# A change to a kernel

A Trainium2 kernel in raw Bass. Each change is traced through the code before it is run; then its result is given, and at the end why.

## The inputs

From the reference program:

~~~python
kernel_name = 'mk_prb_d1_jaxref_r4_5b9f2b'
~~~

The reference program's inputs, by name, type and shape:

~~~text
L0_attn_hidden_states: float32 [2, 4096, 256]
L0_attn_Wq: float32 [256, 256]
L0_attn_bq: float32 [256]
L0_attn_Wk: float32 [256, 256]
L0_attn_bk: float32 [256]
L0_attn_Wv: float32 [256, 256]
L0_attn_bv: float32 [256]
L0_attn_Wo: float32 [256, 256]
L0_attn_bo: float32 [256]
L0_ffn_Wg: float32 [8, 256, 256]
L0_ffn_Wu: float32 [8, 256, 256]
L0_ffn_Wd: float32 [8, 256, 256]
L0_ffn_Wr: float32 [256, 8]
L0_ffn_temperature: float32 [1]
~~~

## The kernel

This version passes the check below. Parts that the changes do not touch are left out, as marked.

~~~python
import concourse.bass as bass
from concourse import mybir
from contextlib import ExitStack
F32 = mybir.dt.float32
BF16 = mybir.dt.bfloat16
F32R = mybir.dt.float32r
ALU = mybir.AluOpType
ACT = mybir.ActivationFunctionType
AX = mybir.AxisListType
P = 128
B, S, D = 2, 4096, 256
H, HD = 16, 16
E, FI = 8, 256
TOK = B * S
KC = D // P
GT = 512
NG = TOK // GT
GPB = S // GT
TPG = GT // P
NT = TOK // P
HEADS = B * H
KB = S // P
QH = S // 2
QSUB = QH // GT
QT = QH // P
MAXW = 1024
MAXU = S // MAXW
UNITS = QT * MAXU
AHEAD = 16
SUPERS = 2 * B * H
TERMS = 3 * HD
ROWSM = TERMS + 2
VC = 32
PRING = 16
STB = 3
SLOTS = KB * QSUB + 1
ROWS_AT = 26
DIVIDE_AT = 14
SCALE = HD ** -0.5
EPS = 1e-5
CENTER, LOWER, UPPER = 0.36787944117144233, 0.5 - 0.28768207245178085, 0.5
TINY = 1e-8
DMA = 16
def tools(nc, ctx):
    def sb(name, shape, dt):
        return ctx.enter_context(nc.sbuf_tensor(name, shape, dt))
    def pb(name, shape, dt):
        return ctx.enter_context(nc.psum_tensor(name, shape, dt))
    def sem(name):
        return ctx.enter_context(nc.semaphore(name))
    return sb, pb, sem
def wait_alone(engine, sem, value, passed):
    engine.wait_ge(sem, value)
    engine.sem_inc(passed, 1)
def product(nc, out, lhs, rhs, low_low=False):
    terms = [(a, b) for k in range(len(lhs)) for a, b in ((0, 0), (0, 1), (1, 0)) + (((1, 1),) if low_low else ())]
    terms = [(k, a, b) for k in range(len(lhs)) for a, b in terms[:len(terms) // len(lhs)]]
    for n, (k, a, b) in enumerate(terms):
        last = nc.tensor.matmul(out, lhs[k][a], rhs[k][b], start=(n == 0), stop=(n == len(terms) - 1))
    return last
def setup_phase(nc, a, c):
    with ExitStack() as ctx:
        sb, pb, sem = tools(nc, ctx)
# ... lines 64 to 80 left out
        def _(sp):
            for n, name in enumerate(("Wq", "Wk", "Wv", "Wo")):
                sp.dma_start(wnat[:, n, :, :], a[name].rearrange("(c p) i -> p c i", p=P)).then_inc(s_w, DMA)
            sp.dma_start(bq[:, :], a["bq"].rearrange("(c p) -> p c", p=P), allow_slow_non_contiguous=True).then_inc(s_small, DMA)
            sp.dma_start(c.bk[:, :], a["bk"].rearrange("(c p) -> p c", p=P), allow_slow_non_contiguous=True).then_inc(s_small, DMA)
            sp.dma_start(c.bv[:, :], a["bv"].partition_broadcast(P)).then_inc(s_small, DMA)
            sp.dma_start(c.bo[:, :], a["bo"].partition_broadcast(P)).then_inc(s_small, DMA)
            sp.dma_start(temp[:, :], a["temperature"].partition_broadcast(P)).then_inc(s_small, DMA)
            sp.dma_start(wr[:, :, :], a["Wr"].rearrange("(c p) e -> p c e", p=P)).then_inc(s_small, DMA)
            for n, name in enumerate(("Wg", "Wu", "Wd")):
                sp.dma_start(raw[n][:, :, :, :], a[name].rearrange("e (c p) i -> p e c i", p=P)).then_inc(s_raw[n], DMA)
        @block.gpsimd
        def _(pool):
            nc.gpsimd.memset(c.ident[:, :], 0.0).then_inc(s_zero, 1)
            nc.gpsimd.memset(c.before[:, :, :], 1.0).then_inc(s_zero, 1)
            pool.wait_ge(s_zero, 2)
            nc.gpsimd.affine_select(out=c.ident[:, :], in_=c.ident[:, :], compare_op=ALU.not_equal, fill=1.0,
                                    base=0, pattern=[[-1, P]], channel_multiplier=1).then_inc(s_id, 1)
            nc.gpsimd.affine_select(out=c.before[:, :, :], in_=c.before[:, :, :], compare_op=ALU.is_gt, fill=0.0,
                                    base=0, pattern=[[1, E], [-1, E]], channel_multiplier=0).then_inc(s_id, 1)
            pool.wait_ge(s_ehigh, 3 * 2)
            nc.gpsimd.tensor_tensor(c.experts[1][:, 2, E - 2:, :, :], raw[2][:, E - 2:, :, :], c.experts[0][:, 2, E - 2:, :, :], ALU.subtract).then_inc(s_id, 1)
        @block.tensor
        def _(pe):
            pe.wait_ge(s_id, 1)
            pe.wait_ge(s_w, 4 * DMA)
            for n in range(4):
                for i in range(KC):
                    u = KC * n + i
                    if u >= 2:
                        pe.wait_ge(s_low, u - 1)
                    for o in range(KC):
                        last = nc.tensor.transpose(psT[u % 2][:, o * P:(o + 1) * P], wnat[:, n, o, i * P:(i + 1) * P], c.ident[:, :])
                    last.then_inc(s_t, 1)
        @block.scalar
        def _(act):
            for u in range(4 * KC):
                act.wait_ge(s_t, u + 1)
                nc.scalar.activation(c.wT[u // KC][0][:, u % KC, :], psT[u % 2][:, 0:D], ACT.Identity,
                                     scale=SCALE if u < KC else 1.0).then_inc(s_high, 1)
            for n in range(3):
                act.wait_ge(s_raw[n], DMA)
                for e0 in (0, E // 2):
                    nc.scalar.activation(c.experts[0][:, n, e0:e0 + E // 2, :, :], raw[n][:, e0:e0 + E // 2, :, :], ACT.Identity).then_inc(s_ehigh, 1)
        @block.vector
        def _(dve):
            for n in range(4):
                for i in range(KC):
                    u = KC * n + i
                    dve.wait_ge(s_high, u + 1)
                    nc.vector.scalar_tensor_tensor(out=c.wT[n][1][:, i, :], in0=psT[u % 2][:, 0:D], scalar=SCALE if n == 0 else 1.0,
                                                   in1=c.wT[n][0][:, i, :].bitcast(F32), op0=ALU.mult, op1=ALU.subtract).then_inc(s_low, 1)
            dve.wait_ge(s_id, 1)
            nc.vector.memset(c.eps[:, :], EPS).then_inc(s_const, 1)
            dve.wait_ge(s_small, 6 * DMA)
            nc.vector.tensor_scalar(c.bqs[:, :], bq[:, :], SCALE, None, ALU.mult).then_inc(s_const, 1)
            nc.vector.reciprocal(c.rtemp[:, :], temp[:, :]).then_inc(s_const, 1)
            nc.vector.tensor_copy(c.wr[0][:, :, :], wr[:, :, :]).then_inc(s_const, 1)
            dve.wait_ge(s_const, 4)
            nc.vector.tensor_tensor(c.wr[1][:, :, :], wr[:, :, :], c.wr[0][:, :, :], ALU.subtract).then_inc(s_const, 1)
            for n in range(3):
                for half, e0 in enumerate((0, E // 2)):
                    e1 = E - 2 if n == 2 and e0 else e0 + E // 2
                    dve.wait_ge(s_ehigh, 2 * n + half + 1)
                    nc.vector.tensor_tensor(c.experts[1][:, n, e0:e1, :, :], raw[n][:, e0:e1, :, :], c.experts[0][:, n, e0:e1, :, :],
                                            ALU.subtract).then_inc(s_const, 1)
MISC = (("x", 0), ("x", 1), ("route", 0), ("q", 0), ("q", 1), ("k", 0), ("k", 1), ("v", 0), ("v", 1))
MISC_AFTER = {1: (0, 1), 2: (2,), 3: (3, 4), 5: (5, 6), 7: (7, 8)}
SPLITS = 2 * KC
LINKS = 25
def token_phase(nc, a, c):
    with ExitStack() as ctx:
        sb, pb, sem = tools(nc, ctx)
# ... lines 154 to 196 left out
        passed = sem("passed")
        block = ctx.enter_context(nc.Block())
        def rolled(engine, before, body):
            before()
            with engine.Fori(0, NG // 2 - 1) as gg:
                body(2 * gg, 0, False, True)
                body(2 * gg + 1, 1, False, True)
            body(NG - 2, 0, False, False)
            body(NG - 1, 1, True, False)
        def tokens_of(dram, g):
            return dram[bass.ds(g * GT, GT), :].rearrange("(t p) d -> p t d", p=P)
        @block.sync
        def _(sp):
            def load(g, par):
                sp.dma_start(x_in[par][:, :, :], tokens_of(a["x"], g)).then_inc(x_loaded[par], DMA)
            def store_parts(g):
                for u in range(SPLITS):
                    w, half = divmod(u, KC)
                    wait_alone(sp, misc_free, g * len(MISC) + KC + 1 + u + 1, passed)
                    sp.dma_start(c.parts_d[w, :, bass.ds((g // GPB) * D + half * P, P), bass.ds((g % GPB) * GT, GT)].rearrange("r p t -> p r t"),
                                 part[u % 2][:, :, :].bitcast(F32)).then_inc(parts_stored[u % 2], DMA)
            def store_v(g):
                for i in range(2):
                    wait_alone(sp, misc_free, g * len(MISC) + len(MISC) - 1 + i, passed)
                    sp.dma_start(c.v_d[bass.ds(g * GT + 2 * i * P, 2 * P), :].rearrange("(t p) d -> p t d", p=P),
                                 v_sb[i][:, :, :]).then_inc(v_stored[i], DMA)
            def before():
                for i in range(2):
                    sp.sem_inc(base_stored[i], DMA)
                    sp.sem_inc(parts_stored[i], DMA)
                    sp.sem_inc(v_stored[i], DMA)
                load(0, 0)
                load(1, 1)
                store_parts(0)
                store_v(0)
            def body(g, par, last, more):
                if more:
                    sp.wait_ge(xn_done, g + 1)
                    wait_alone(sp, base_init, g + 1, passed)
                    load(g + 2, par)
                if not last:
                    store_parts(g + 1)
                    store_v(g + 1)
                wait_alone(sp, down_used, (g + 1) * E * 2 + 2, passed)
                sp.dma_start(tokens_of(c.base_d, g), base[par][:, :, :]).then_inc(base_stored[par], DMA)
            rolled(sp, before, body)
            for i in range(2):
                sp.wait_ge(base_stored[i], (NG // 2 + 1) * DMA)
                sp.wait_ge(parts_stored[i], (SPLITS // 2 * NG + 1) * DMA)
                sp.wait_ge(v_stored[i], (NG + 1) * DMA)
        def pieces(pair, c0=0, cols=None):
            return [[v[:, k, c0:c0 + cols if cols else None] for v in pair] for k in range(KC)]
        def tile_of(pair, t):
            return pieces(pair, t * P, P)
        @block.tensor
        def _(pe):
            def misc_unit(g, par, n, first):
                kind, i = MISC[n]
                if n >= 2 or not first:
                    pe.wait_ge(misc_free, g * len(MISC) + n - 1)
                bank = misc[(par * len(MISC) + n) % 2]
                if kind == "x":
                    pe.wait_ge(xn_done, g + 1)
                    for t in range(TPG):
                        last = nc.tensor.transpose(bank[:, t * P:(t + 1) * P], xn[:, t, i * P:(i + 1) * P], c.ident[:, :])
                elif kind == "route":
                    pe.wait_ge(misc_free, g * len(MISC) + KC)
                    for t in range(TPG):
                        last = product(nc, bank[:, t * E:(t + 1) * E], tile_of(xT[par], t), pieces(c.wr), low_low=True)
                elif kind in "qk":
                    last = product(nc, bank[:, :], pieces(c.wT["qk".index(kind)], i * P, P), pieces(xT[par]))
                else:
                    for j in range(2):
                        last = product(nc, bank[:, j * D:(j + 1) * D], tile_of(xT[par], 2 * i + j), pieces(c.wT[2]))
                last.then_inc(misc_full, 1)
            def expert(w, e, c0, cols):
                return [[v[:, w, e, k, c0:c0 + cols] for v in c.experts] for k in range(KC)]
            def gate_up(g, par, e):
                for half in range(KC):
                    pe.wait_ge(hid_ready, (g * E + e) * KC + half + 1)
                    for w, bank in ((0, gate[half]), (1, up[half])):
                        last = product(nc, bank[:, :], expert(w, e, half * P, P), pieces(xT[par]))
                    last.then_inc(gu_full, 1)
            def down_proj(g, e):
                idx = g * E + e
                pe.wait_ge(hl_ready, idx * KC + KC + 2)
                for hf in range(2):
                    pe.wait_ge(down_used, idx * 2 + hf + 1)
                    for j in range(2):
                        t = 2 * hf + j
                        last = product(nc, down[hf][:, j, :], tile_of(hid[e % 2], t), expert(2, e, 0, D))
                    last.then_inc(down_full, 1)
            def before():
                for n in range(len(MISC)):
                    misc_unit(0, 0, n, True)
            def body(g, par, last, more):
                for e in range(E):
                    gate_up(g, par, e)
                    if e:
                        down_proj(g, e - 1)
                    if not last:
                        for n in MISC_AFTER.get(e, ()):
                            misc_unit(g + 1, 1 - par, n, False)
                down_proj(g, E - 1)
            rolled(pe, before, body)
        @block.scalar
        def _(act):
            def root(g):
                act.wait_ge(stats_done, g + 1)
                nc.scalar.activation(std[:, :], mv[:, :, 1], ACT.Sqrt, bias=c.eps[:, 0:1]).then_inc(std_done, 1)
            def misc_unit(g, par, n):
                kind, i = MISC[n]
                if kind == "route":
                    act.wait_ge(misc_free, g * len(MISC) + n + 1)
                    nc.scalar.activation(rt[:, 1, :, :], rt[:, 0, :, :], ACT.Exp, scale=-1.0).then_inc(exp_given, 1)
                    act.wait_ge(dist_ready, g + 1)
                    nc.scalar.activation(rt[:, 6, :, :], rt[:, 5, :, :], ACT.Exp, scale=-1.0 / 0.1).then_inc(exp_given, 1)
                    nc.scalar.activation(rt[:, 7, :, :], rt[:, 5, :, :], ACT.Exp, scale=-1.0 / 0.3).then_inc(exp_given, 1)
                    return
                if kind == "v":
                    return
                act.wait_ge(misc_full, g * len(MISC) + n + 1)
                bank = misc[(par * len(MISC) + n) % 2]
                if kind == "x":
                    nc.scalar.activation(xT[par][0][:, i, :], bank[:, :], ACT.Identity).then_inc(xh_ready, 1)
                    return
                u = (0 if kind == "q" else KC) + i
                bias = c.bqs if kind == "q" else c.bk
                act.wait_ge(parts_stored[u % 2], (g * (SPLITS // 2) + u // 2 + 1) * DMA)
                nc.scalar.activation(part[u % 2][:, 0, :], bank[:, :], ACT.Identity, bias=bias[:, i:i + 1]).then_inc(high_given, 1)
            def before():
                root(0)
                for n in range(len(MISC)):
                    misc_unit(0, 0, n)
            def body(g, par, last, more):
                for e in range(E):
                    for half in range(KC):
                        act.wait_ge(gu_full, (g * E + e) * KC + half + 1)
                        nc.scalar.activation(gated[half][:, :], gate[half][:, :], ACT.Silu).then_inc(silu_done, 1)
                    for half in range(KC):
                        act.wait_ge(hid_ready, (g * E + e) * KC + half + 1 + 2)
                        nc.scalar.activation(hid[e % 2][0][:, half, :], hraw[half][:, :], ACT.Identity).then_inc(hh_ready, 1)
                    if not last:
                        if e == 0:
                            root(g + 1)
                        for n in MISC_AFTER.get(e, ()):
                            misc_unit(g + 1, 1 - par, n)
            rolled(act, before, body)
        @block.gpsimd
        def _(pool):
            def base_start(g, par):
                pool.wait_ge(x_loaded[par], (g // 2 + 1) * DMA)
                pool.wait_ge(base_stored[par], (g // 2 + 1) * DMA)
                for t in range(TPG):
                    ins = nc.gpsimd.tensor_tensor(base[par][:, t, :], x_in[par][:, t, :], c.bo[:, :], ALU.add)
                ins.then_inc(base_init, 1)
            def before():
                pool.sem_inc(hl_ready, 2)
                base_start(0, 0)
            def body(g, par, last, more):
                for e in range(E):
                    for half in range(KC):
                        pool.wait_ge(hh_ready, (g * E + e) * KC + half + 1)
                        nc.gpsimd.tensor_tensor(hid[e % 2][1][:, half, :], hraw[half][:, :], hid[e % 2][0][:, half, :],
                                                ALU.subtract).then_inc(hl_ready, 1)
                    if e == 0 and not last:
                        base_start(g + 1, 1 - par)
            rolled(pool, before, body)
        @block.vector
        def _(dve):
            def step(instruction, s, value):
                instruction.then_inc(s, 1)
                dve.wait_ge(s, value)
            def norm(g, par, first):
                dve.wait_ge(x_loaded[par], (g // 2 + 1) * DMA)
                for t in range(TPG):
                    ins = nc.vector.bn_stats(stats[:, t, :], x_in[par][:, t, :])
                ins.then_inc(vchain, 1)
                wait_alone(dve, vchain, g * LINKS + 1, passed)
                for t in range(TPG):
                    ins = nc.vector.bn_aggr(mv[:, t, :], stats[:, t, :])
# ... lines 378 to 388 left out
                def link(instruction):
                    count[0] += 1
                    step(instruction, vchain, g * LINKS + count[0])
                z, ez, den, inh, off, dist, w, fb, zone, rank = (rt[:, i, :, :] for i in range(10))
                wsum, none, some, fsum, total, rtotal = (rs[:, i, :] for i in range(6))
                def over(v):
                    return v.unsqueeze(2).broadcast_to([P, TPG, E])
# ... lines 396 to 433 left out
            def misc_unit(g, par, n):
# ... lines 435 to 444 left out
                elif kind in ("q", "k"):
                    u = (0 if kind == "q" else KC) + i
                    bias = c.bqs if kind == "q" else c.bk
                    dve.wait_ge(high_given, g * SPLITS + u + 1)
                    nc.vector.scalar_tensor_tensor(out=part[u % 2][:, 1, :], in0=misc[(par * len(MISC) + n) % 2][:, :], scalar=bias[:, i:i + 1],
                                                   in1=part[u % 2][:, 0, :].bitcast(F32), op0=ALU.add, op1=ALU.subtract).then_inc(misc_free, 1)
                elif kind == "v":
                    dve.wait_ge(misc_full, g * len(MISC) + n + 1)
                    bank = misc[(par * len(MISC) + n) % 2]
# ... lines 454 to 456 left out
            def add_expert(g, par, e):
                idx = g * E + e
                dve.wait_ge(down_used, idx * 2 + 2)
                if e == 0:
                    dve.wait_ge(base_init, g + 1)
                for hf in range(2):
                    dve.wait_ge(down_full, idx * 2 + hf + 1)
                    for j in range(2):
                        t = 2 * hf + j
                        ins = nc.vector.scalar_tensor_tensor(out=base[par][:, t, :], in0=down[hf][:, j, :], scalar=wts[par][:, t, e:e + 1],
                                                             in1=base[par][:, t, :], op0=ALU.mult, op1=ALU.add)
                    ins.then_inc(down_used, 1)
            def before():
                dve.sem_inc(hid_ready, 2)
                dve.sem_inc(down_used, 2)
                norm(0, 0, True)
                for n in range(len(MISC)):
                    misc_unit(0, 0, n)
            def body(g, par, last, more):
                for e in range(E):
                    for half in range(KC):
                        dve.wait_ge(silu_done, (g * E + e) * KC + half + 1)
                        dve.wait_ge(hl_ready, (g * E + e) * KC + half + 1)
                        nc.vector.tensor_tensor(hraw[half][:, :], gated[half][:, :], up[half][:, :], ALU.mult).then_inc(hid_ready, 1)
                    if e:
                        add_expert(g, par, e - 1)
                    if not last:
                        if e == 0:
                            norm(g + 1, 1 - par, False)
                        for n in MISC_AFTER.get(e, ()):
                            misc_unit(g + 1, 1 - par, n)
                add_expert(g, par, E - 1)
            rolled(dve, before, body)
def attention_phase(nc, a, c):
    with ExitStack() as ctx:
        sb, pb, sem = tools(nc, ctx)
        RING = 2
        kr = [sb(f"kr{i}", [P, S], F32R) for i in range(RING)]
        qr = [sb(f"qr{i}", [P, S], F32R) for i in range(RING)]
        pr = sb("pr", [P, PRING, GT], F32)
        vst = [sb(f"vst{i}", [P, KB, VC], F32) for i in range(RING)]
        oT = sb("oT", [P, GT], F32)
        mx = [sb(f"mx{i}", [P, QT, MAXU], F32) for i in range(2)]
        nm = sb("nm", [P, QT], F32)
        nmp = sb("nmp", [P, 2, QT], F32R)
        mrow = sb("mrow", [2 * QT, P], F32R)
        den = sb("den", [P, S // P], F32)
        rden = sb("rden", [P, S // P], F32)
        recs = sb("recs", [P, GT], F32)
        whole = sb("whole", [P, GT], F32)
        sc = [pb(f"sc{i}", [P, MAXW], F32) for i in range(2)]
        st = [pb(f"st{i}", [P, GT], F32) for i in range(STB)]
        pv = pb("pv", [P, GT], F32)
        qk_loaded = sem("qk_loaded")
        v_loaded = sem("v_loaded")
        ones_set = sem("ones_set")
        v_cols = sem("v_columns_set")
        sc_full = sem("sc_full")
        sc_read = sem("sc_read")
        max_chain = sem("max_chain")
        st_full = sem("st_full")
        st_read = sem("st_read")
        rows_in = sem("rows_in")
        pv_done = sem("pv_done")
        sums_ready = sem("sums_ready")
        sums_stored = sem("sums_stored")
        den_in = sem("den_in")
        den_inverted = sem("den_inverted")
        rden_stored = sem("rden_stored")
        parts_in = sem("sums_and_reciprocals_in")
        divided = sem("divided")
        attn_stored = sem("attn_stored")
        passed = sem("passed_a")
        QK_LOADS = 2 * 3 * 2
        V_LOADS = 4
        QK_EVERY, V_EVERY = 3, 5
        ROW_MOVES = 4
        SUM_STORES = 2 * QSUB
        PERH = 4
        PER = 2 * PERH
        LAST = HEADS // PERH - 1
        READ_PRE, PV_PRE, SC_PRE = STB, PRING // QSUB, 2
        block = ctx.enter_context(nc.Block())
        def rolled(engine, body):
            body(0, True, False)
            with engine.Fori(1, LAST) as i:
                body(i, False, False)
            body(LAST, False, True)
        def slot_of(kb, j, final=False):
            return QSUB * kb + j + (kb > ROWS_AT and not final)
        ROWS_SLOT = QSUB * (ROWS_AT + 1)
        @block.sync
        def _(sp):
            def load(n, par, piece):
                w, rest = divmod(QK_LOADS - 1 - piece, QK_LOADS // 2)
                grp, term = divmod(rest, 3)
                dst, hl = ((qr, (0, 1, 0)), (kr, (0, 0, 1)))[w]
                r0 = 64 * grp + HD * term
                sp.dma_start(dst[par][r0:r0 + HD, :].bitcast(F32), c.parts_d[w, hl[term], bass.ds(n * HD, HD), :]).then_inc(qk_loaded, DMA)
            def load_v(n, par, piece):
                kbs = KB // V_LOADS
                sp.dma_start(vst[par][:, piece * kbs:(piece + 1) * kbs, 0:HD],
                             c.v_d[bass.ds((n // H) * S + piece * kbs * P, kbs * P), bass.ds((n % H) * HD, HD)].rearrange("(t p) d -> p t d", p=P)
                             ).then_inc(v_loaded, DMA)
            def rows(par, hf):
                for grp in range(2):
                    for hl in range(2):
                        r = 64 * grp + TERMS + hl
                        sp.dma_start(qr[par][r:r + 1, hf * QH:(hf + 1) * QH].bitcast(F32).rearrange("r (t q) -> r t q", q=P),
                                     mrow[hl * QT:(hl + 1) * QT, :].bitcast(F32)).then_inc(rows_in, DMA)
            def sums(s, n, hf):
                wait_alone(sp, sums_ready, s + 2, passed)
                for j in range(QSUB):
                    cols = slice(hf * QH + j * GT, hf * QH + (j + 1) * GT)
                    sp.dma_start(c.sums_d[bass.ds(n * HD, HD), cols], oT[VC * j:VC * j + HD, :]).then_inc(sums_stored, DMA)
                    sp.dma_start(c.den_d[bass.ds(n, 1), cols], oT[VC * j + HD:VC * j + HD + 1, :]).then_inc(sums_stored, DMA)
            sp.sem_inc(sums_stored, DMA)
            sp.wait_ge(ones_set, 2)
            for piece in range(QK_LOADS):
                load(0, 0, piece)
            sp.wait_ge(v_cols, 4)
            for piece in range(V_LOADS):
                load_v(0, 0, piece)
            wait_alone(sp, st_read, READ_PRE + 1, passed)
            rows(0, 0)
            def body(i, first, last):
                for q in range(PER):
                    s, n, par, hf = PER * i + q, PERH * i + q // 2, q // 2 % RING, q % 2
                    ending = last and q // 2 == PERH - 1
                    if hf == 0 and not ending:
                        wait_alone(sp, st_full, s * SLOTS + 1, passed)
                        wait_alone(sp, pv_done, s * KB + PV_PRE, passed)
                        for piece in range(QK_LOADS):
                            wait_alone(sp, pv_done, s * KB + PV_PRE + 1 + QK_EVERY * piece // 2, passed)
                            load(n + 1, 1 - par, piece)
                    if not (ending and hf):
                        wait_alone(sp, st_read, s * SLOTS + ROWS_SLOT + 2 + READ_PRE, passed)
                        rows(par if hf == 0 else 1 - par, 1 - hf)
                    sums(s, n, hf)
                    if hf == 0 and not ending:
                        for piece in range(V_LOADS):
                            wait_alone(sp, pv_done, (s + 1) * KB + PV_PRE + V_EVERY * (piece + 1), passed)
                            load_v(n + 1, 1 - par, piece)
            rolled(sp, body)
            sp.wait_ge(sums_stored, (SUPERS * SUM_STORES + 1) * DMA)
        @block.gpsimd
        def _(pool):
            for t in kr:
                nc.gpsimd.memset(t[:, :].bitcast(F32), 1.0).then_inc(ones_set, 1)
            for t in vst:
                nc.gpsimd.memset(t[:, :, HD:HD + 1], 1.0).then_inc(v_cols, 1)
                nc.gpsimd.memset(t[:, :, HD + 1:VC], 0.0).then_inc(v_cols, 1)
            def divide(n):
                wait_alone(pool, sums_stored, ((n + 1) * 2 * SUM_STORES + 1) * DMA, passed)
                nc.gpsimd.dma_start(den[:, :], c.den_d[bass.ds(n, 1), :].rearrange("o (p f) -> (o p) f", p=P)).then_inc(den_in, DMA)
                wait_alone(pool, den_inverted, n + 1, passed)
                nc.gpsimd.dma_start(c.rden_d[bass.ds(n, 1), :].rearrange("o (p f) -> (o p) f", p=P), rden[:, :]).then_inc(rden_stored, DMA)
                nc.gpsimd.dma_start(whole[:, :], c.sums_d[bass.ds(n * HD, HD), :].rearrange("r (x t) -> r x t", t=GT)).then_inc(parts_in, DMA)
                wait_alone(pool, rden_stored, (n + 1) * DMA, passed)
                nc.gpsimd.dma_start(recs[:, :], c.rden_d[bass.ds(n, 1), :].rearrange("o (x t) -> o x t", t=GT).broadcast_to([HD, S // GT, GT])).then_inc(parts_in, DMA)
                wait_alone(pool, parts_in, (n + 1) * 2 * DMA, passed)
                nc.gpsimd.tensor_tensor(whole[:, :], whole[:, :], recs[:, :], ALU.mult).then_inc(divided, 1)
                wait_alone(pool, divided, n + 1, passed)
                nc.gpsimd.dma_start(c.attn_d[bass.ds(n * HD, HD), :].rearrange("r (x t) -> r x t", t=GT), whole[:, :]).then_inc(attn_stored, DMA)
                wait_alone(pool, attn_stored, (n + 1) * DMA, passed)
            with pool.Fori(0, HEADS) as n:
                divide(n)
        @block.tensor
        def _(pe):
            def max_unit(g, u, par, hf):
                t, k = divmod(u, MAXU)
                q0 = hf * QH + t * P
                pe.wait_ge(sc_read, g - 1 + SC_PRE)
                for grp in range(2):
                    r0, k0 = 64 * grp, k * MAXW + grp * GT
                    last = nc.tensor.matmul(sc[u % 2][:, grp * GT:(grp + 1) * GT], qr[par][r0:r0 + TERMS, q0:q0 + P],
                                            kr[par][r0:r0 + TERMS, k0:k0 + GT], start=True, stop=True)
                last.then_inc(sc_full, 1)
            def score_pair(s, kb, j0, par, hf, final):
                x = slot_of(kb, j0, final)
                pe.wait_ge(st_read, s * SLOTS + x + 1 - STB + 2 + READ_PRE)
                for grp in range(2):
                    r0, q0 = 64 * grp, hf * QH + (j0 + grp) * GT
                    nc.tensor.matmul(st[(x + grp) % STB][:, :], kr[par][r0:r0 + ROWSM, kb * P:(kb + 1) * P],
                                     qr[par][r0:r0 + ROWSM, q0:q0 + GT], start=True, stop=True).then_inc(st_full, 1)
            def turned():
                nc.tensor.transpose(st[ROWS_SLOT % STB][0:2 * QT, 0:P], nmp[:, :, :].rearrange("p h t -> p (h t)").bitcast(F32),
                                    c.ident[:, :]).then_inc(st_full, 1)
            def times_v(s, kb, par, final, half):
                cols = slice(half * GT // 2, (half + 1) * GT // 2)
                if half == 0:
                    pe.wait_ge(st_read, s * SLOTS + slot_of(kb, QSUB - 1, final) + 2 + READ_PRE)
                for j in range(QSUB):
                    last = nc.tensor.matmul(pv[VC * j:VC * (j + 1), cols], vst[par][:, kb, :], pr[:, (QSUB * kb + j) % PRING, cols],
                                            start=(kb == 0 and half == 0), stop=(kb == KB - 1), skip_group_check=True)
                if half:
                    last.then_inc(pv_done, 1)
            pe.sem_inc(pv_done, PV_PRE)
            pe.wait_ge(qk_loaded, QK_LOADS * DMA)
            for u in range(UNITS + 2):
                max_unit(u, u % UNITS, 0, u // UNITS)
            pe.wait_ge(max_chain, 3)
            turned()
            for u in range(UNITS + 2, UNITS + AHEAD):
                max_unit(u, u % UNITS, 0, u // UNITS)
            def body(i, first, last):
                for q in range(PER):
                    s, n, par, hf = PER * i + q, PERH * i + q // 2, q // 2 % RING, q % 2
                    ending = last and q // 2 == PERH - 1
                    for kb in range(KB):
                        if kb == 0:
                            pe.wait_ge(rows_in, (s + 1) * ROW_MOVES * DMA)
                        if hf == 0 and not ending and 2 * kb + AHEAD == UNITS:
                            pe.wait_ge(qk_loaded, (n + 2) * QK_LOADS * DMA)
                        for half in range(2):
                            score_pair(s, kb, 2 * half, par, hf, ending and hf)
                            u = 2 * kb + AHEAD + half
                            to = q + 1 + u // UNITS
                            if not (last and to >= PER):
                                max_unit(UNITS * (s + 1) + u, u % UNITS, to // 2 % RING, to % 2)
                            if kb == 0:
                                if not (first and q == 0):
                                    times_v(s - 1, KB - 1, par if hf else 1 - par, False, half)
                                if half and hf == 0:
                                    pe.wait_ge(v_loaded, (n + 1) * V_LOADS * DMA)
                            else:
                                if kb == 1 and half == 0:
                                    pe.wait_ge(sums_ready, s + 1)
                                times_v(s, kb - 1, par, ending and hf, half)
                        if kb == ROWS_AT and not (ending and hf):
                            pe.wait_ge(max_chain, 3 * (s + 1) + 3)
                            pe.wait_ge(st_read, s * SLOTS + ROWS_SLOT - STB + 2 + READ_PRE)
                            turned()
            rolled(pe, body)
            for half in range(2):
                times_v(SUPERS - 1, KB - 1, RING - 1, True, half)
        @block.scalar
        def _(act):
            act.sem_inc(st_read, READ_PRE)
            act.sem_inc(sums_ready, 1)
            def rows_kept():
                nc.scalar.activation(mrow[:, :], st[ROWS_SLOT % STB][0:2 * QT, 0:P], ACT.Identity).then_inc(st_read, 1)
            def sums_kept(s):
                act.wait_ge(pv_done, (s + 1) * KB + PV_PRE)
                act.wait_ge(sums_stored, (s * SUM_STORES + 1) * DMA)
                nc.scalar.activation(oT[:, :], pv[:, :], ACT.Identity).then_inc(sums_ready, 1)
            act.wait_ge(st_full, 1)
            rows_kept()
            def body(i, first, last):
                for q in range(PER):
                    s, hf = PER * i + q, q % 2
                    for kb in range(KB):
                        act.wait_ge(pv_done, s * KB + kb + 1)
                        for j in range(QSUB):
                            x = slot_of(kb, j, last and q == PER - 1)
                            act.wait_ge(st_full, s * SLOTS + x + 2)
                            nc.scalar.activation(pr[:, (QSUB * kb + j) % PRING, :], st[x % STB][:, :], ACT.Exp).then_inc(st_read, 1)
                        if kb == 0 and not (first and q == 0):
                            sums_kept(s - 1)
                        if kb == ROWS_AT and not (last and q == PER - 1):
                            act.wait_ge(rows_in, (s + 1) * ROW_MOVES * DMA)
                            act.wait_ge(st_full, s * SLOTS + ROWS_SLOT + 2)
                            rows_kept()
            rolled(act, body)
            sums_kept(SUPERS - 1)
        @block.vector
        def _(dve):
            dve.sem_inc(sc_read, SC_PRE)
            def max_unit(g, u, par):
                dve.wait_ge(sc_full, g + 1)
                nc.vector.reduce_max(mx[par][:, u // MAXU, u % MAXU:u % MAXU + 1], sc[u % 2][:, :], AX.X).then_inc(sc_read, 1)
            def negated(s, par):
                dve.wait_ge(sc_read, (s + 1) * UNITS + SC_PRE)
                nc.vector.tensor_reduce(nm[:, :], mx[par][:, :, :], AX.X, ALU.max, negate=True).then_inc(max_chain, 1)
            def high_part(s):
                dve.wait_ge(max_chain, 3 * s + 1)
                nc.vector.tensor_copy(nmp[:, 0, :], nm[:, :]).then_inc(max_chain, 1)
            def low_part(s):
                dve.wait_ge(max_chain, 3 * s + 2)
                nc.vector.tensor_tensor(nmp[:, 1, :], nm[:, :], nmp[:, 0, :], ALU.subtract).then_inc(max_chain, 1)
            def inverted(n):
                dve.wait_ge(den_in, (n + 1) * DMA)
                if not isinstance(n, int) or n:
                    dve.wait_ge(rden_stored, n * DMA)
                nc.vector.reciprocal(rden[:, :], den[:, :]).then_inc(den_inverted, 1)
            for u in range(UNITS):
                max_unit(u, u, 0)
            negated(0, 0)
            high_part(0)
            low_part(0)
            for u in range(AHEAD):
                max_unit(UNITS + u, u, 1)
            def body(i, first, last):
                for q in range(PER):
                    s = PER * i + q
                    for kb in range(KB):
                        for half in range(2):
                            u = 2 * kb + AHEAD + half
                            to = q + 1 + u // UNITS
                            if not (last and to >= PER):
                                max_unit(UNITS * (s + 1) + u, u % UNITS, to % 2)
                            if last and q == PER - 1:
                                continue
                            if u == UNITS:
                                negated(s + 1, (q + 1) % 2)
                            if u == UNITS + 1:
                                dve.wait_ge(st_full, s * SLOTS + 1)
                                high_part(s + 1)
                            if u == UNITS + 2:
                                low_part(s + 1)
                        if kb == DIVIDE_AT and q % 2 == 0 and not (first and q == 0):
                            inverted(PERH * i + q // 2 - 1)
            rolled(dve, body)
            inverted(HEADS - 1)
def output_phase(nc, a, c):
    with ExitStack() as ctx:
        sb, pb, sem = tools(nc, ctx)
        DEEP = 4
        base = [sb(f"o_base{i}", [P, TPG, D], F32) for i in range(DEEP)]
        attn = [sb(f"attn{i}", [P, KC, GT], F32) for i in range(DEEP)]
        attT = [[sb(f"attT{i}{hl}", [P, KC, GT], F32R) for hl in range(2)] for i in range(2)]
        ob = [[pb(f"ob{i}{k}", [P, 2, D], F32) for k in range(2)] for i in range(2)]
        base_in = [sem(f"base_in{i}") for i in range(DEEP)]
        attn_in = [sem(f"attn_in{i}") for i in range(DEEP)]
        stored = [sem(f"stored{i}") for i in range(DEEP)]
        high_ready = sem("attT_high_ready")
        low_ready = sem("attT_low_ready")
        ob_full = sem("ob_full")
        sum_ready = sem("sum_ready")
        block = ctx.enter_context(nc.Block())
        def tokens_of(dram, g):
            return dram[g * GT:(g + 1) * GT, :].rearrange("(t p) d -> p t d", p=P)
        @block.sync
        def _(sp):
            for g in range(NG):
                i, b, c0 = g % DEEP, g // GPB, (g % GPB) * GT
                if g >= DEEP:
                    sp.wait_ge(low_ready, (g - DEEP + 1) * KC)
                sp.dma_start(attn[i][:, :, :], c.attn_d[b * D:(b + 1) * D, c0:c0 + GT].rearrange("(k p) t -> p k t", p=P)).then_inc(attn_in[i], DMA)
                if g >= DEEP:
                    sp.wait_ge(stored[i], (g // DEEP) * DMA)
                sp.dma_start(base[i][:, :, :], tokens_of(c.base_d, g)).then_inc(base_in[i], DMA)
            for i in range(DEEP):
                sp.wait_ge(stored[i], (NG // DEEP) * DMA)
        @block.gpsimd
        def _(pool):
            for g in range(NG):
                pool.wait_ge(sum_ready, g + 1)
                nc.gpsimd.dma_start(tokens_of(a["out"], g), base[g % DEEP][:, :, :]).then_inc(stored[g % DEEP], DMA)
        @block.tensor
        def _(pe):
            for g in range(NG):
                pe.wait_ge(low_ready, (g + 1) * KC)
                if g >= 2:
                    pe.wait_ge(sum_ready, g - 1)
                for t in range(TPG):
                    last = product(nc, ob[g % 2][t // 2][:, t % 2, :], [[v[:, k, t * P:(t + 1) * P] for v in attT[g % 2]] for k in range(KC)],
                                   [[v[:, k, :] for v in c.woT] for k in range(KC)])
                last.then_inc(ob_full, 1)
        @block.scalar
        def _(act):
            for g in range(NG):
                act.wait_ge(attn_in[g % DEEP], (g // DEEP + 1) * DMA)
                if g >= 2:
                    act.wait_ge(ob_full, g - 1)
                for k in range(KC):
                    nc.scalar.activation(attT[g % 2][0][:, k, :], attn[g % DEEP][:, k, :], ACT.Identity).then_inc(high_ready, 1)
        @block.vector
        def _(dve):
            def low(g):
                if g >= 2:
                    dve.wait_ge(ob_full, g - 1)
                for k in range(KC):
                    dve.wait_ge(high_ready, g * KC + k + 1)
                    nc.vector.tensor_tensor(attT[g % 2][1][:, k, :], attn[g % DEEP][:, k, :], attT[g % 2][0][:, k, :],
                                            ALU.subtract).then_inc(low_ready, 1)
            low(0)
            for g in range(NG):
                if g + 1 < NG:
                    low(g + 1)
                dve.wait_ge(ob_full, g + 1)
                dve.wait_ge(base_in[g % DEEP], (g // DEEP + 1) * DMA)
                for i in range(2):
                    ins = nc.vector.tensor_tensor(base[g % DEEP][:, 2 * i:2 * i + 2, :], ob[g % 2][i][:, :, :],
                                                  base[g % DEEP][:, 2 * i:2 * i + 2, :], ALU.add)
                ins.then_inc(sum_ready, 1)
class Kept:
    pass
def layer(nc, x, Wq, bq, Wk, bk, Wv, bv, Wo, bo, Wg, Wu, Wd, Wr, temperature, out):
# ... lines 846 to 848 left out
    c.parts_d = nc.dram_tensor("parts_d", (2, 2, B * D, S), F32, kind="Internal").ap()
    c.sums_d = nc.dram_tensor("sums_d", (B * D, S), F32, kind="Internal").ap()
    c.den_d = nc.dram_tensor("den_d", (HEADS, S), F32, kind="Internal").ap()
    c.rden_d = nc.dram_tensor("rden_d", (HEADS, S), F32, kind="Internal").ap()
    c.attn_d = nc.dram_tensor("attn_d", (B * D, S), F32, kind="Internal").ap()
    c.base_d = nc.dram_tensor("base_d", (TOK, D), F32, kind="Internal").ap()
    c.v_d = nc.dram_tensor("v_d", (TOK, D), F32, kind="Internal").ap()
    with ExitStack() as ctx:
        sb, _, _ = tools(nc, ctx)
        c.ident = sb("ident", [P, P], F32)
# ... lines 859 to 864 left out
            c.before = sb("before", [P, E, E], F32)
# ... lines 866 to 872 left out
_INS = ["L0_attn_hidden_states", "L0_attn_Wq", "L0_attn_bq", "L0_attn_Wk", "L0_attn_bk", "L0_attn_Wv", "L0_attn_bv", "L0_attn_Wo",
        "L0_attn_bo", "L0_ffn_Wg", "L0_ffn_Wu", "L0_ffn_Wd", "L0_ffn_Wr", "L0_ffn_temperature"]
def kernel(**inputs):
# ... lines 876 to 880 left out
    for name in _INS:
        arr = _np.ascontiguousarray(inputs[name])
        arrays[f"in_{name}"] = arr
        args.append(nc.dram_tensor(f"in_{name}", arr.shape, mybir.dt.from_np(arr.dtype), kind="ExternalInput").ap())
    args.append(nc.dram_tensor("out_0", (B, S, D), F32, kind="ExternalOutput").ap())
# ... lines 886 to 888 left out
~~~

## The check

Each version is built for the chip and then run in the instruction-level simulator with its race detector on. The run must end, and the outputs must be finite and agree with the reference within bounds. A version can fail by a data race, a semaphore race, a deadlock, NaN or inf, wrong values, a read of memory that it has not written, or a refusal by the build. The simulator fills memory that was never written with NaN and refuses most reads of bytes that still belong to an earlier tile. The race detector takes semaphore waits and drains, with what follows from them, as order. Queue order serves between TensorE's matmuls and transposes, except in the row-tile case below; on another engine it does not order a compute instruction's write after an earlier compute instruction's read, whatever the distance. It also counts as data races, when nothing orders them, two engines on one PSUM bank and 32-partition quadrant, reads included; two matmuls from different row tiles of one tiling mode into one bank and quadrant; and two Pool instructions in which different Q7 cores both read or both write the same 16 partitions, the cores being counted from each operand's start partition. A wait on an engine's compute instruction covers its earlier compute instructions. Most reads of SBUF or PSUM bytes last written under another tensor's name are refused, padding included.

## Change 1, to the kernel above

~~~diff
--- before.py
+++ after.py
@@ -500,6 +500,7 @@
         nm = sb("nm", [P, QT], F32)
         nmp = sb("nmp", [P, 2, QT], F32R)
         mrow = sb("mrow", [2 * QT, P], F32R)
+        identr = sb("identr", [P, P], F32R)
         den = sb("den", [P, S // P], F32)
         rden = sb("rden", [P, S // P], F32)
         recs = sb("recs", [P, GT], F32)
@@ -518,6 +519,8 @@
         st_read = sem("st_read")
         rows_in = sem("rows_in")
         pv_done = sem("pv_done")
+        first_half = sem("first_half_of_sums")
+        identr_set = sem("identr_set")
         sums_ready = sem("sums_ready")
         sums_stored = sem("sums_stored")
         den_in = sem("den_in")
@@ -537,11 +540,9 @@
         LAST = HEADS // PERH - 1
         READ_PRE, PV_PRE, SC_PRE = STB, PRING // QSUB, 2
         block = ctx.enter_context(nc.Block())
-        def rolled(engine, body):
-            body(0, True, False)
-            with engine.Fori(1, LAST) as i:
-                body(i, False, False)
-            body(LAST, False, True)
+        def in_turn(body):
+            for i in range(LAST + 1):
+                body(i, i == 0, i == LAST)
         def slot_of(kb, j, final=False):
             return QSUB * kb + j + (kb > ROWS_AT and not final)
         ROWS_SLOT = QSUB * (ROWS_AT + 1)
@@ -565,7 +566,7 @@
                         sp.dma_start(qr[par][r:r + 1, hf * QH:(hf + 1) * QH].bitcast(F32).rearrange("r (t q) -> r t q", q=P),
                                      mrow[hl * QT:(hl + 1) * QT, :].bitcast(F32)).then_inc(rows_in, DMA)
             def sums(s, n, hf):
-                wait_alone(sp, sums_ready, s + 2, passed)
+                wait_alone(sp, sums_ready, 2 * s + 4, passed)
                 for j in range(QSUB):
                     cols = slice(hf * QH + j * GT, hf * QH + (j + 1) * GT)
                     sp.dma_start(c.sums_d[bass.ds(n * HD, HD), cols], oT[VC * j:VC * j + HD, :]).then_inc(sums_stored, DMA)
@@ -597,7 +598,7 @@
                         for piece in range(V_LOADS):
                             wait_alone(sp, pv_done, (s + 1) * KB + PV_PRE + V_EVERY * (piece + 1), passed)
                             load_v(n + 1, 1 - par, piece)
-            rolled(sp, body)
+            in_turn(body)
             sp.wait_ge(sums_stored, (SUPERS * SUM_STORES + 1) * DMA)
         @block.gpsimd
         def _(pool):
@@ -619,7 +620,7 @@
                 wait_alone(pool, divided, n + 1, passed)
                 nc.gpsimd.dma_start(c.attn_d[bass.ds(n * HD, HD), :].rearrange("r (x t) -> r x t", t=GT), whole[:, :]).then_inc(attn_stored, DMA)
                 wait_alone(pool, attn_stored, (n + 1) * DMA, passed)
-            with pool.Fori(0, HEADS) as n:
+            for n in range(HEADS):
                 divide(n)
         @block.tensor
         def _(pe):
@@ -640,8 +641,8 @@
                     nc.tensor.matmul(st[(x + grp) % STB][:, :], kr[par][r0:r0 + ROWSM, kb * P:(kb + 1) * P],
                                      qr[par][r0:r0 + ROWSM, q0:q0 + GT], start=True, stop=True).then_inc(st_full, 1)
             def turned():
-                nc.tensor.transpose(st[ROWS_SLOT % STB][0:2 * QT, 0:P], nmp[:, :, :].rearrange("p h t -> p (h t)").bitcast(F32),
-                                    c.ident[:, :]).then_inc(st_full, 1)
+                nc.tensor.matmul(st[ROWS_SLOT % STB][0:2 * QT, 0:P], nmp[:, :, :].rearrange("p h t -> p (h t)"), identr[:, :],
+                                 start=True, stop=True).then_inc(st_full, 1)
             def times_v(s, kb, par, final, half):
                 cols = slice(half * GT // 2, (half + 1) * GT // 2)
                 if half == 0:
@@ -651,11 +652,14 @@
                                             start=(kb == 0 and half == 0), stop=(kb == KB - 1), skip_group_check=True)
                 if half:
                     last.then_inc(pv_done, 1)
+                elif kb == KB - 1:
+                    last.then_inc(first_half, 1)
             pe.sem_inc(pv_done, PV_PRE)
             pe.wait_ge(qk_loaded, QK_LOADS * DMA)
             for u in range(UNITS + 2):
                 max_unit(u, u % UNITS, 0, u // UNITS)
             pe.wait_ge(max_chain, 3)
+            pe.wait_ge(identr_set, 1)
             turned()
             for u in range(UNITS + 2, UNITS + AHEAD):
                 max_unit(u, u % UNITS, 0, u // UNITS)
@@ -680,26 +684,31 @@
                                 if half and hf == 0:
                                     pe.wait_ge(v_loaded, (n + 1) * V_LOADS * DMA)
                             else:
-                                if kb == 1 and half == 0:
-                                    pe.wait_ge(sums_ready, s + 1)
+                                if kb == 1:
+                                    pe.wait_ge(sums_ready, 2 * s + 1 + half)
                                 times_v(s, kb - 1, par, ending and hf, half)
                         if kb == ROWS_AT and not (ending and hf):
                             pe.wait_ge(max_chain, 3 * (s + 1) + 3)
                             pe.wait_ge(st_read, s * SLOTS + ROWS_SLOT - STB + 2 + READ_PRE)
                             turned()
-            rolled(pe, body)
+            in_turn(body)
             for half in range(2):
                 times_v(SUPERS - 1, KB - 1, RING - 1, True, half)
         @block.scalar
         def _(act):
             act.sem_inc(st_read, READ_PRE)
-            act.sem_inc(sums_ready, 1)
+            act.sem_inc(sums_ready, 2)
+            nc.scalar.activation(identr[:, :], c.ident[:, :], ACT.Identity).then_inc(identr_set, 1)
             def rows_kept():
                 nc.scalar.activation(mrow[:, :], st[ROWS_SLOT % STB][0:2 * QT, 0:P], ACT.Identity).then_inc(st_read, 1)
-            def sums_kept(s):
-                act.wait_ge(pv_done, (s + 1) * KB + PV_PRE)
-                act.wait_ge(sums_stored, (s * SUM_STORES + 1) * DMA)
-                nc.scalar.activation(oT[:, :], pv[:, :], ACT.Identity).then_inc(sums_ready, 1)
+            def sums_kept(s, half):
+                cols = slice(half * GT // 2, (half + 1) * GT // 2)
+                if half == 0:
+                    act.wait_ge(first_half, s + 1)
+                    act.wait_ge(sums_stored, (s * SUM_STORES + 1) * DMA)
+                else:
+                    act.wait_ge(pv_done, (s + 1) * KB + PV_PRE)
+                nc.scalar.activation(oT[:, cols], pv[:, cols], ACT.Identity).then_inc(sums_ready, 1)
             act.wait_ge(st_full, 1)
             rows_kept()
             def body(i, first, last):
@@ -711,14 +720,15 @@
                             x = slot_of(kb, j, last and q == PER - 1)
                             act.wait_ge(st_full, s * SLOTS + x + 2)
                             nc.scalar.activation(pr[:, (QSUB * kb + j) % PRING, :], st[x % STB][:, :], ACT.Exp).then_inc(st_read, 1)
-                        if kb == 0 and not (first and q == 0):
-                            sums_kept(s - 1)
+                            if kb == 0 and j % 2 and not (first and q == 0):
+                                sums_kept(s - 1, j // 2)
                         if kb == ROWS_AT and not (last and q == PER - 1):
                             act.wait_ge(rows_in, (s + 1) * ROW_MOVES * DMA)
                             act.wait_ge(st_full, s * SLOTS + ROWS_SLOT + 2)
                             rows_kept()
-            rolled(act, body)
-            sums_kept(SUPERS - 1)
+            in_turn(body)
+            for half in range(2):
+                sums_kept(SUPERS - 1, half)
         @block.vector
         def _(dve):
             dve.sem_inc(sc_read, SC_PRE)
@@ -766,7 +776,7 @@
                                 low_part(s + 1)
                         if kb == DIVIDE_AT and q % 2 == 0 and not (first and q == 0):
                             inverted(PERH * i + q // 2 - 1)
-            rolled(dve, body)
+            in_turn(body)
             inverted(HEADS - 1)
 def output_phase(nc, a, c):
     with ExitStack() as ctx:
~~~

### Trace

1. The hunks, in order.
- New SBUF tensor `identr`, [128, 128] F32R, 512 bytes per partition.
- New semaphores `first_half`, `identr_set`.
- `rolled` becomes `in_turn`: i = 0..7 unrolled on SP, PE, ACT, DVE.
- SP `sums` waits `sums_ready >= 2*s + 4`.
- Pool's `Fori` over heads becomes a Python loop.
- `turned()` becomes an F32R matmul, `nmp` stationary, `identr` moving, into `st[ROWS_SLOT % STB][0:32, 0:128]`.
- `times_v` increments `first_half` on the last matmul of half 0 at kb = 31.
- PE waits `identr_set >= 1` before the first `turned()`.
- PE at kb == 1 waits `sums_ready >= 2*s + 1 + half`, for both halves.
- ACT presets `sums_ready` to 2 and writes `identr`. `sums_kept(s, half)` reads `pv[:, cols]` by halves, after the exps j = 1 and j = 3 of kb = 0.
- The tail calls `sums_kept(63, half)` twice.

2. Constants. KB = 32, QSUB = 4, QT = 16, UNITS = 64, SUPERS = 64, SLOTS = 129, ROWS_SLOT = 108, PV_PRE = 4, READ_PRE = 3, PER = 8, LAST = 7. `pv` is [128, 512] F32: 2 KiB per partition, exactly one bank. Half 0 is columns 0:256, half 1 is columns 256:512. Each `times_v` writes partitions 32j:32j+32 for j = 0..3, so all four quadrants.

3. Unrolling. `in_turn` passes first = (i == 0) and last = (i == 7), the same flags `rolled` gave. Semaphore values and `bass.ds` offsets become integers. In `inverted`, `not isinstance(n, int) or n` skips the `rden_stored` wait only for n = 0, where the value would be 0. The largest wait, `sums_stored >= (64*8 + 1)*16 = 8208`, is unchanged. The instruction streams grow about threefold; on a limit to their length the Trainium skill does not say. The trip structure is preserved.

4. `identr` and `turned()`. Is `identr` written before it is read? ACT's activation writes all 128 × 128 under that name and increments `identr_set`; `pe.wait_ge(identr_set, 1)` stands before the first `turned()`, and later ones follow on the same queue. The phase boundary that orders `c.ident` lies in `layer`, which is partly left out. Shapes: lhsT [128, 32], rhs [128, 128], out [32, 128] fp32 in PSUM, equal to nmp transposed. Both operands are F32R, as in the `qr`/`kr` matmuls. The bank `st[108 % 3] = st[0]` and the waits on `max_chain` and `st_read` are unchanged. ACT's next instruction, `rows_kept`, touches neither `identr` nor `c.ident`. The `identr_set` wait closes this place.

5. `sums_ready` counts. Preset 2; `sums_kept(s, 0)` brings it to 2s + 3, `sums_kept(s, 1)` to 2s + 4. SP's `2*s + 4` means both halves of `oT` are written: 4 for s = 0, 130 for s = 63, and the total is 2 + 128 = 130. Overwriting `oT`: half 0 waits `sums_stored >= (8s + 1)*16`, all stores of super s − 1, and half 1 follows that wait on the same sequencer. `oT` is covered both ways.

6. `first_half` counts. `times_v(s, 31, ..., 0)` is called once per super: in super s + 1 at kb = 0, or in the tail for s = 63. Increment number s + 1 matches `act.wait_ge(first_half, s + 1)`. Matmuls complete in program order, as the Trainium skill, "TensorE: Matmul & The Clock Gate", states, so the increment covers all four of half 0.

7. Deadlock? Super s = 1, kb = 0. ACT: exps j = 0, 1 need score slots 0, 1; `sums_kept(0, 0)` needs `first_half >= 1`; exps j = 2, 3 need slots 2, 3; `sums_kept(0, 1)` needs `pv_done >= 36`. PE half 0: `times_v(0, 31, half 0)` waits `st_read >= slot_of(31, 3) + 5 = 133`, given by the last exp of super 0. PE half 1: `score_pair` with x = 2 waits `st_read >= 129 + 2 + 1 − 3 + 2 + 3 = 134`, the exp j = 0 of super 1, which needs no sums. `sums_stored >= 16` is preset; for later s it needs SP `sums(s − 1)`, which depends only on earlier supers. At kb = 1 PE waits 3, then 4, both given within ACT's kb = 0. No cycle forms.

8. ACT's half-0 read against PE's half-1 write at kb = 31. PE order in super 1, kb = 0: `times_v(0, 31, half 0)` increments `first_half` to 1; `score_pair` waits `st_read >= 134`; `max_unit` waits `sc_read`; `times_v(0, 31, half 1)` writes `pv[:, 256:512]` with no wait, since `if half == 0:` guards the only one. ACT order: exp j = 0 (`st_read` 134), exp j = 1 (135), then the read of `pv[:, 0:256]`. Does PE's write wait for that read? PE knows only exp j = 0, which precedes it; `sc_read` comes from DVE, whose waits are on PE's increments, its own increments and DMA counts. Does the read wait for the write? ACT knows `first_half >= 1`, `st_full` for slots 0 and 1, and `pv_done >= 33`, which is 4 + 29, the unit kb = 28. All lie before the half-1 matmuls. Two engines therefore reach bank `pv`, all quadrants, unordered. The Trainium skill, "PSUM — Partial Sum Buffer", states that disjoint columns of one bank and quadrant still collide, and the check counts this as a data race. The removed line `act.wait_ge(pv_done, (s + 1) * KB + PV_PRE)` covered both halves before any read.

9. A second pair, at kb = 1 of super 1. PE half 0 waits `sums_ready >= 3` and writes `pv[:, 0:256]` with start=True. ACT's read of `pv[:, 256:512]` is the increment to 4. PE's own wait there is `st_read >= 129 + 3 + 5 = 137`, exp j = 3, which precedes that read. `score_pair(1, 1, 0)` waits 129 + 4 + 3 = 136. So this write is not ordered after the read; the read knows only `pv_done >= 36` and slot 3. Same bank, second conflict. The start flag clears bits, not data, so the values read would stay intact.

10. Middle and last trips. Super 32 repeats both pairs with `first_half >= 32` and `sums_ready >= 65`. In the tail PE issues `times_v(63, 31, half 0)` and half 1 back to back, while `sums_kept(63, 0)` waits only `first_half >= 64` and the stores: the pair of step 8 once more.

11. Weighing. Operands, counts and liveness hold in steps 3 to 7. A build refusal over the F32R matmul or the stream length is possible but not shown by any printed line. The pair of step 8 lacks an order on every schedule and is met first, at the start of super 1; step 9 follows one kb later. The forecast is a data race, a PSUM bank conflict on `pv` between ScalarE's half read and TensorE's write of the other half.

Verdict before the run: it fails with a data race (chance of passing: 3 in 100).

### Result

The version failed with a data race.

~~~text
PsumBankConflict: PSUM bank conflict (core 0): Activation READ(pv) and the earlier PE WRITE(pv) both use PSUM bank 7, partitions 0-31, and nothing orders them: the earlier instruction is PE instruction #8247 and engine Activation is only synchronized with PE instructions through #8242.
Prior Instruction I-9014 :  PE Matmult out=[dt.float32@pv_set+256:[[512, 32], [1, 256]]] in=[dt.float32@pr_set+6400:[[8192, 128], [1, 256]], dt.float32@vst0_set+992:[[1024, 128], [1, 32]]] start_tensor_calc=False stop_tensor_calc=True tile_size=(128, 32) tile_position=(0, 0) 
Current Instruction I-51842 : ACT Activation wait:S[sums_stored]>=16 out=[dt.float32@oT_set:[[512, 128], [1, 256]]] in=[dt.float32@pv_set:[[512, 128], [1, 256]], 0, 1, 0] func=ActivationFunctionType.Identity  update:S[sums_ready]++1
~~~

## Trying a fix

Step 8 found it: `sums_kept(0, 0)` is the Activation READ, and PE #8247, a half-1 matmul at column 256, is the WRITE in bank 7; `first_half` synchronizes only through #8242. Step 9's pair needs order too. The allocations fill all eight banks, so waits must serve.

~~~diff
--- before.py
+++ after.py
@@ -648,4 +648,6 @@
                 if half == 0:
                     pe.wait_ge(st_read, s * SLOTS + slot_of(kb, QSUB - 1, final) + 2 + READ_PRE)
+                elif kb == KB - 1:
+                    pe.wait_ge(sums_ready, 2 * s + 3)
                 for j in range(QSUB):
                     last = nc.tensor.matmul(pv[VC * j:VC * (j + 1), cols], vst[par][:, kb, :], pr[:, (QSUB * kb + j) % PRING, cols],
@@ -685,6 +687,6 @@
                                     pe.wait_ge(v_loaded, (n + 1) * V_LOADS * DMA)
                             else:
-                                if kb == 1:
-                                    pe.wait_ge(sums_ready, 2 * s + 1 + half)
+                                if kb == 1 and half == 0:
+                                    pe.wait_ge(sums_ready, 2 * s + 2)
                                 times_v(s, kb - 1, par, ending and hf, half)
                         if kb == ROWS_AT and not (ending and hf):
~~~

The order on `pv` becomes half-0 write, read, half-1 write, read, next super's write. The tail waits 129, supplied by `sums_kept(63, 0)`. No cycle appears: score slots 2 and 3 are issued before PE waits, and the half-0 read needs only slots 0 and 1, `first_half` and earlier stores. A later fault from the unrolling or the F32R turn could still show, but the first super already ran past both, so passing is likely. Chance of passing: 85 in 100.

The patched version passed the check.

The run confirms the two waits together, in every super and in the tail; neither hunk was run alone, and the patched version was not run on a chip. It cures the fault and keeps the half reads, giving up their overlap with TensorE's writes to `pv`. The forecast's "needs only slots 0 and 1" omits the exps' wait `pv_done >= 33` in super 1, met earlier by kb = 28. Its "the first super already ran past both" holds for the F32R turn only: `rolled` already called `body(0, True, False)` outside its loop, and the newly unrolled trips 1 to 6 had not been reached.

## Why change 1 failed

The rule comes from the message and the Trainium skill, "PSUM — Partial Sum Buffer": two engines on one bank and quadrant need an order, even on disjoint columns. Before the change, `act.wait_ge(pv_done, (s + 1) * KB + PV_PRE)` protected the whole read, and `pe.wait_ge(sums_ready, s + 1)` held back both halves of `times_v(s, 0, ...)`.

By that page, an overlap on a chip raises `PSUM_COLLISION` and mostly corrupts the read (not run).

The trace in hindsight. Step 8 decided it and named the reported pair.

Step 3, "The largest wait ... 8208", is false: the tail `times_v(63, 31, ...)` waits `st_read >= 63*129 + 127 + 5 = 8259`. Its "about threefold" fits SP, PE, ACT and DVE (3 bodies to 8); Pool's loop grows 32-fold.

Step 9, "the values read would stay intact", is false for a colliding read, which by the PSUM page mostly returns wrong data. Step 9's pair itself was not reported, and no run tested it alone; the patched version orders it as well.

The build accepted the F32R matmul and the unrolled streams, and the patched version keeps both. Step 4 left the ordering of `c.ident` to left-out lines of `layer`.

To carry over. When a PSUM evacuation is split by columns, check whether the pieces share a bank and quadrant. If they do, each engine's access needs an order, such as a semaphore wait gives, against every access of another engine to that bank and quadrant, other columns included.
